# A change to a kernel

A Trainium2 kernel in Tile. Each change is traced through the code before it is run; then its result is given, and at the end why.

## The inputs

The reference program's inputs, by name, type and shape:

~~~text
x: float32 [4, 56, 56, 96]
L0_conv_norm_w: float32 [96]
L0_conv_norm_b: float32 [96]
L0_conv_in_w: float32 [384, 96]
L0_conv_out_w: float32 [96, 192]
L0_conv_ssm_dtw: float32 [4, 192, 12]
L0_conv_ssm_dtb: float32 [4, 192]
L0_conv_ssm_xw: float32 [4, 44, 192]
L0_conv_ssm_Alog: float32 [4, 192, 16]
L0_conv_ssm_D: float32 [4, 192]
L0_conv_dir_w: float32 [4]
L0_conv_norm2_w: float32 [96]
L0_conv_norm2_b: float32 [96]
L0_conv_ffn_w1: float32 [384, 96]
L0_conv_ffn_b1: float32 [384]
L0_conv_ffn_w2: float32 [96, 384]
L0_conv_ffn_b2: float32 [96]
L1_conv_dw_w: float32 [96, 1, 3, 3]
L1_conv_dw_b: float32 [96]
L1_conv_bn1_g: float32 [96]
L1_conv_bn1_b: float32 [96]
L1_conv_bn1_m: float32 [96]
L1_conv_bn1_v: float32 [96]
L1_conv_pw_w: float32 [96, 96]
L1_conv_pw_b: float32 [96]
L1_conv_bn2_g: float32 [96]
L1_conv_bn2_b: float32 [96]
L1_conv_bn2_m: float32 [96]
L1_conv_bn2_v: float32 [96]
L1_conv_ln_g: float32 [96]
L1_conv_ln_b: float32 [96]
L1_conv_in_proj_w: float32 [384, 96]
L1_conv_conv_w: float32 [192, 1, 3, 3]
L1_conv_conv_b: float32 [192]
L1_conv_x_proj_w: float32 [4, 38, 192]
L1_conv_dt_w: float32 [4, 192, 6]
L1_conv_dt_b: float32 [4, 192]
L1_conv_A_logs: float32 [768, 16]
L1_conv_Ds: float32 [768]
L1_conv_out_norm_g: float32 [192]
L1_conv_out_norm_b: float32 [192]
L1_conv_out_proj_w: float32 [96, 192]
L1_conv_fus_w: float32 [96, 192]
L1_conv_fus_b: float32 [96]
L1_conv_fus_ln_g: float32 [96]
L1_conv_fus_ln_b: float32 [96]
L2_attn_Wqkv: float32 [96, 288]
L2_attn_bqkv: float32 [288]
L2_attn_Wff: float32 [96, 96]
L2_attn_bff: float32 [96]
L2_ffn_W1: float32 [384, 96]
L2_ffn_b1: float32 [384]
L2_ffn_W2: float32 [96, 384]
L2_ffn_b2: float32 [96]
L3_attn_Wqkv: float32 [96, 288]
L3_attn_bqkv: float32 [288]
L3_attn_Wff: float32 [96, 96]
L3_attn_bff: float32 [96]
L3_ffn_W1: float32 [384, 96]
L3_ffn_b1: float32 [384]
L3_ffn_W2: float32 [96, 384]
L3_ffn_b2: float32 [96]
~~~

## The kernel

This version passes the check below. Parts that the changes do not touch are left out, as marked.

~~~python
from contextlib import ExitStack
from itertools import chain, cycle
import numpy as np
import concourse.bass as bass
import concourse.tile as tile
from concourse import mybir
from concourse._compat import with_exitstack
from concourse.masks import make_identity
F32 = mybir.dt.float32
F16 = mybir.dt.float16
BF16 = mybir.dt.bfloat16
F8 = mybir.dt.float8e5
AF = mybir.ActivationFunctionType
ALU = mybir.AluOpType
AX = mybir.AxisListType
NB = 4
HS = 56
L = HS * HS
C = 96
DI = 192
NS = 16
NE = 2
NG = 3
NQ = 4
NT = 112
CW = 448
CR = CW // HS
NCW = L // CW
CS = 448
ROW = CS + 2
WIDE = NG * ROW + 2
INNER = slice(2, CS + 2)
NCS = L // CS
RANK = (12, 6)
NW, LATE_NW = 13, 20
NWIN = 5
OWN = ()
OWN_TAIL = ()
SPARE = (0.9, 2.4)
ACT_LIMIT, PE_LIMIT = 4.0, 7.0
BANKS, LATE_BANKS = 2, 4
DEPTH, LATE_DEPTH = 3, 6
WARM, PER_P = 6.8, 1.6
ORDER = (((0, 0), (0, 1), (1, 0), (1, 1)), ((0, 1), (1, 0), (1, 1), (0, 0)))
WD = NE * 128 + NE * C + NE + NE * NQ * NG
EXP_AND_LN = 6
class Cols:
    def __init__(self, rows):
        self.rows, self.parts, self.at, self.n = rows, [], {}, 0
    def add(self, name, a):
        a = np.asarray(a)
        a = a.reshape(a.shape[0], -1)
        if a.shape[0] < self.rows:
            a = np.concatenate([a, np.zeros((self.rows - a.shape[0], a.shape[1]), a.dtype)], 0)
        self.at[name] = (self.n, a.shape[1])
        self.parts.append(a)
        self.n += a.shape[1]
    def array(self):
        return np.ascontiguousarray(np.concatenate(self.parts, 1))
def _in_blocks(w):
    u, z = w[..., :DI], w[..., DI:]
    return np.concatenate([u[..., :128], z[..., :128], u[..., 128:], z[..., 128:]], -1)
def lay_out(i):
    i = {k: np.asarray(v) for k, v in i.items()}
    c96, c128, w96, w128, q96, q128 = Cols(C), Cols(128), Cols(C), Cols(128), Cols(C), Cols(128)
    p0, p1 = "L0_conv_", "L1_conv_"
    for n in ("norm_w", "norm_b", "norm2_w", "norm2_b", "ffn_b2"):
        c96.add("0" + n, i[p0 + n][:, None])
    for n in (
        "dw_b bn1_g bn1_b bn1_m bn1_v pw_b bn2_g bn2_b bn2_m bn2_v ln_g ln_b fus_b fus_ln_g fus_ln_b"
    ).split():
        c96.add("1" + n, i[p1 + n][:, None])
    by_row = lambda w: w.reshape(-1, 32, 3, 3).transpose(2, 1, 0, 3).reshape(C, -1)
    c96.add("1dw_w", by_row(i[p1 + "dw_w"]))
    c96.add("1conv_w", by_row(i[p1 + "conv_w"]))
    for l in "23":
        c96.add(l + "bq", i[f"L{l}_attn_bqkv"][:C, None])
        c96.add(l + "bff", i[f"L{l}_attn_bff"][:, None])
        c96.add(l + "b2", i[f"L{l}_ffn_b2"][:, None])
        c128.add(l + "b1", i[f"L{l}_ffn_b1"].reshape(3, 128).T)
    scan = (
        (i[p0 + "ssm_xw"], i[p0 + "ssm_dtw"], i[p0 + "ssm_dtb"], i[p0 + "ssm_Alog"], i[p0 + "ssm_D"]),
        (
            i[p1 + "x_proj_w"],
            i[p1 + "dt_w"],
            i[p1 + "dt_b"],
            i[p1 + "A_logs"].reshape(4, DI, NS),
            i[p1 + "Ds"].reshape(4, DI),
        ),
    )
    wd = np.zeros((2, 4, 128, WD), np.float32)
    for l, (xw, dw, db, al, dd) in enumerate(scan):
        r = RANK[l]
        for k in range(4):
            t = xw[k].T
            m = np.zeros((128, NE, 2, 64), np.float32)
            cb = np.stack([t[:, r + NS :], t[:, r : r + NS]], -1).reshape(NE, C, 4, NQ, 2)
            m[:C, :, 0, :32] = cb.swapaxes(2, 3).reshape(NE, C, 32).swapaxes(0, 1)
            m[:C, :, 0, 32 : 32 + r] = t[:, :r].reshape(NE, C, r).swapaxes(0, 1)
            m[:, :, 1, :32] = m[:, :, 1, 32:] = m[:, :, 0, :32]
            wt = np.zeros((128, DI), np.float32)
            wt[32 : 32 + r] = dw[k].T
            bias = np.zeros((128, NE), np.float32)
            bias[:C] = db[k].reshape(NE, C).T
            a = al[k].reshape(NE, NG, 32, 4, NQ).transpose(2, 3, 0, 4, 1).reshape(128, -1)
            wd[l, k] = np.concatenate([m.reshape(128, -1), wt, bias, a], 1)
        c128.add(f"{l}D", dd.T.reshape(NE, C, 4).swapaxes(0, 1))
    c128.add("0dir", np.broadcast_to(i[p0 + "dir_w"], (128, 4)))
    c128.add("0b1", i[p0 + "ffn_b1"].reshape(3, 128).T)
    for n, v in (
        ("1conv_b", i[p1 + "conv_b"][:, None]),
        ("1g", i[p1 + "out_norm_g"][:, None]),
        ("1b", i[p1 + "out_norm_b"][:, None]),
    ):
        c128.add(n + "a", v[:128])
        c128.add(n + "b", v[128:])
    w96.add("0in", _in_blocks(i[p0 + "in_w"].T))
    w96.add("1in", _in_blocks(i[p1 + "in_proj_w"].T))
    w96.add("0w1", i[p0 + "ffn_w1"].T)
    w96.add("1pw", i[p1 + "pw_w"])
    f = i[p1 + "fus_w"].T
    w96.add("1fa", f[:C])
    w96.add("1fb", f[C:])
    w96.add("1out", i[p1 + "out_proj_w"])
    w = i[p0 + "out_w"].T
    w128.add("0outa", w[:128])
    w128.add("0outb", w[128:])
    w128.add("0w2", i[p0 + "ffn_w2"].T.reshape(3, 128, C).transpose(1, 0, 2))
    for l in "23":
        w96.add(l + "qkv", i[f"L{l}_attn_Wqkv"])
        w96.add(l + "ff", i[f"L{l}_attn_Wff"])
        q96.add(l + "w1", i[f"L{l}_ffn_W1"].T)
        q128.add(l + "w2", i[f"L{l}_ffn_W2"].T.reshape(3, 128, C).transpose(1, 0, 2))
    bqkv = np.stack([i[f"L{l}_attn_bqkv"] for l in "23"])
    cols = {"c96": c96, "c128": c128, "w96": w96, "w128": w128, "q96": q96, "q128": q128}
    arrays = {"x": np.ascontiguousarray(i["x"]).reshape(NB, L, C), "bqkv": bqkv, "wd": wd}
    arrays.update({k: v.array() for k, v in cols.items()})
    return arrays, {k: v.at for k, v in cols.items()}
class Net:
    def __init__(self, ctx, tc, aps, at, out):
        self.tc, self.nc, self.aps, self.at, self.out = tc, tc.nc, aps, at, out
        pool = lambda name, **kw: ctx.enter_context(tc.tile_pool(name=name, **kw))
        self.const = pool("const", bufs=1)
        self.big = pool("big", bufs=1)
        self.psum = pool("psum", bufs=1, space=bass.MemoryType.PSUM)
        self.dram = pool("dram", bufs=1, space=bass.MemoryType.DRAM)
        self.nw, self.nwin, self.depth, self.banks, self.ring = NW, NWIN, DEPTH, BANKS, None
        self.setup()
        self.dg = None
        self.kept = (0, 0, 0)
        self.ready = set()
        self.live, self.g = [], {}
        self.backlog, self.paced = [0.0, 0.0], False
        self.work, self.tables = 0.0, False
        self.both = self.big.tile([C, NE, L], F32, name="U")
        self.U = [self.both[:, e] for e in range(NE)]
        self.Y = [self.big.tile([C, L], F32, name=f"Y{e}") for e in range(NE)]
        self.wp = pool("work", bufs=2)
        self.scan_pool = ExitStack()
        self.sp = self.scan_pool.enter_context(tc.tile_pool(name="scan", bufs=2))
        self.pool = pool
        d = lambda name, *shape: [self.dram.tile(list(shape), F32, name=f"{name}{i}") for i in range(NB)]
        self.ud, self.zd, self.yd, self.xrd = d("u", DI, L), d("z", DI, L), d("y", DI, L), d("xr", C, L)
        self.xw, self.mw = d("x", C, L + 2 * HS), d("m", DI, L + 2 * HS)
        self.xd, self.md = [[t[:, HS : HS + L] for t in a] for a in (self.xw, self.mw)]
    def late(self):
        self.scan_pool.close()
        self.wp = self.pool("late", bufs=2)
        self.nw, self.nwin, self.depth, self.banks = LATE_NW, LATE_DEPTH + 1, LATE_DEPTH, LATE_BANKS
        tags = (("ps", BANKS), ("da0", 1), ("da1", 1), ("da2", 1), ("pp", 1), ("b", 1), ("y", 1))
        self.ring = cycle([t for t in tags for _ in range(t[1])])
    def ps(self):
        tag, bufs = next(self.ring) if self.ring else ("ps", BANKS)
        return self.psum.tile([128, 512], F32, tag=tag, name=tag, bufs=bufs)
    def w(self, rows=128):
        return self.wp.tile([128, CW], F32, tag="w", name="w", bufs=self.nw)[:rows]
    def par(self, group, name):
        a, n = self.at[group][name]
        return self.tiles[group][:, a : a + n]
    def fold(self, name, w, g=None):
        nc = self.nc
        n = w.shape[1]
        o = self.const.tile([C, n], F32, name=name)
        if g is not None:
            nc.vector.tensor_scalar_mul(o, w, g)
            w = o
        ps = self.ps()
        nc.tensor.matmul(ps[:C, :n], self.avg96, w, start=True, stop=True)
        nc.vector.tensor_tensor(o, w, ps[:C, :n], ALU.subtract)
        return o
    def fold_bias(self, name, w, b, extra=None):
        nc = self.nc
        o = self.const.tile([128, 3], F32, name=name)
        ps = self.ps()
        for m in range(3):
            nc.tensor.matmul(ps[:, m : m + 1], w[:, 128 * m : 128 * m + 128], b, start=True, stop=True)
        if extra is None:
            nc.vector.tensor_copy(o, ps[:, :3])
        else:
            nc.vector.tensor_tensor(o, ps[:, :3], extra, ALU.add)
        return o
    def small(self, name, rows, cols, *terms):
        nc = self.nc
        o = self.const.tile([rows, cols], F32, name=name)
        ps = self.ps()
        for i, (a, b) in enumerate(terms):
            nc.tensor.matmul(ps[:rows, :cols], a, b, start=i == 0, stop=i == len(terms) - 1)
        nc.vector.tensor_copy(o, ps[:rows, :cols])
        return o
    def setup(self):
        nc, tc, const = self.nc, self.tc, self.const
        par = self.par
        self.tiles = {}
        for g in ("c96", "c128", "w128"):
            t = const.tile(list(self.aps[g].shape), F32, name=g)
            nc.scalar.dma_start(t, self.aps[g])
            self.tiles[g] = t
        self.qkv = const.tile([C + 1, 2, 3 * C], F32, name="qkv")
        for n in range(2):
            nc.scalar.dma_start(self.qkv[C : C + 1, n, :], self.aps["bqkv"][n : n + 1, :])
        self.ident = const.tile([128, 128], F32, name="ident")
        make_identity(nc, self.ident)
        self.four = const.tile([128, 32], F32, name="four")
        nc.vector.tensor_reduce(self.four, self.ident.rearrange("p (d s) -> p d s", s=4), AX.X, ALU.add)
        self.three = const.tile([C, 32], F32, name="three")
        nc.vector.tensor_reduce(self.three, self.ident[:C, :C].rearrange("p (y d) -> p d y", y=3), AX.X, ALU.add)
        self.avg96 = const.tile([C, C], F32, name="avg96")
        nc.vector.memset(self.avg96, 1.0 / C)
        self.cen96 = const.tile([C, C], F32, name="cen96")
        nc.vector.tensor_tensor(self.cen96, self.ident[:C, :C], self.avg96, ALU.subtract)
        self.avg192 = const.tile([128, 1], F32, name="avg192")
        nc.vector.memset(self.avg192, 1.0 / DI)
        self.neg192 = const.tile([128, 128], F32, name="neg192")
        nc.vector.memset(self.neg192, -1.0 / DI)
        self.cen192 = const.tile([128, 128], F32, name="cen192")
        nc.vector.tensor_tensor(self.cen192, self.ident, self.neg192, ALU.add)
        self.power = const.tile([128, 4], F32, name="power")
        nc.vector.memset(self.power, -0.5)
        self.eps = {}
        for e in (1e-5, 1e-6):
            self.eps[e] = const.tile([128, 1], F32, name=f"eps{int(1e6 * e + 0.5)}")
            nc.vector.memset(self.eps[e], e)
        self.mask = const.tile([C, 6, 16], F32, name="mask")
# ... lines 244 to 252 left out
        w = const.tile([128, 4], F32, name="wts")
        m = const.tile([128, 1], F32, name="wmax")
# ... lines 255 to 261 left out
        self.cscale = const.tile([128, 4], F32, name="cscale")
# ... lines 263 to 267 left out
        for l in range(2):
            dv = par("c128", f"{l}D")[:C].rearrange("p (e k) -> p e k", e=NE)
            s = const.tile([C, NE], F32, name=f"dsum{l}")
            if l == 0:
                dw = const.tile([C, NE, 4], F32, name="dw")
# ... lines 273 to 275 left out
            g = const.tile([C, NE, C], F32, name=f"skip{l}")
# ... lines 277 to 280 left out
        for n, bias in (("bn1", "1dw_b"), ("bn2", "1pw_b")):
            s = const.tile([C, 1], F32, name=n + "s")
            t = const.tile([C, 1], F32, name=n + "t")
            nc.scalar.activation(s, par("c96", f"1{n}_v"), AF.Sqrt, bias=self.eps[1e-5][:C])
            nc.vector.reciprocal(s, s)
            nc.vector.tensor_tensor(s, s, par("c96", f"1{n}_g"), ALU.mult)
            nc.vector.tensor_tensor(t, par("c96", bias), par("c96", f"1{n}_m"), ALU.subtract)
            nc.vector.tensor_tensor(t, t, s, ALU.mult)
            nc.vector.tensor_tensor(t, t, par("c96", f"1{n}_b"), ALU.add)
            bn[n] = (s, t)
        self.bn1 = bn["bn1"]
        self.w1q = const.tile([C, 2, 3, 128], F8, name="w1q")
        self.w2q = const.tile([128, 2, 3, C], F8, name="w2q")
        self.b1q = const.tile([128, 2, 3], F32, name="b1q")
        self.b2q = const.tile([C, 2], F32, name="b2q")
        with tc.tile_pool(name="stage", bufs=1) as st:
            self.sel = const.tile([128, NQ, 128], BF16, name="sel")
            parts = st.tile([128, 128], F32, name="parts")
# ... lines 299 to 306 left out
            self.minus = const.tile([128, 64], BF16, name="minus")
            nc.vector.tensor_scalar(self.minus[64:], self.ident[64:, 64:], -1.0, None, ALU.mult)
            self.zeros = const.tile([128, 2 * HS], BF16, name="zeros")
            nc.vector.memset(self.zeros, 0.0)
            t = st.tile([C, 2, 3, 128], F32, name="q96")
            nc.scalar.dma_start(t.rearrange("p l m f -> p (l m f)"), self.aps["q96"])
            nc.vector.tensor_copy(self.w1q, t, saturate=False)
            t = st.tile([128, 2, 3, C], F32, name="q128")
            nc.scalar.dma_start(t.rearrange("p l m f -> p (l m f)"), self.aps["q128"])
            nc.vector.tensor_copy(self.w2q, t, saturate=False)
            for n, l in enumerate("23"):
                t = st.tile([128, 3], F8, name="b1s")
                nc.vector.tensor_copy(t, par("c128", l + "b1"), saturate=False)
                nc.vector.tensor_copy(self.b1q[:, n, :], t)
                t = st.tile([C, 1], F8, name="b2s")
                nc.vector.tensor_copy(t, par("c96", l + "b2"), saturate=False)
                nc.vector.tensor_copy(self.b2q[:, n : n + 1], t)
            t = st.tile(list(self.aps["w96"].shape), F32, name="w96")
# ... lines 325 to 337 left out
            self.wff = const.tile([C, 2, C], F32, name="wff")
            self.wqt = const.tile([C, 2, C], F32, name="wqt")
            for n, l in enumerate("23"):
                f = st.tile([C, 3 * C], F32, name="qkvf")
# ... lines 342 to 350 left out
            t = st.tile([C, C], F32, name="pws")
# ... lines 352 to 357 left out
            for n, s in (("a", slice(0, 128)), ("b", slice(128, DI))):
                rows = s.stop - s.start
                y = self.small("wy" + n, rows, C, (out[:, s], par("w96", "1fb")))
                for l, p in ((self.wyg, "1g"), (self.wyb, "1b")):
                    t = const.tile([rows, C], F32, name="w" + p + n)
                    nc.vector.tensor_scalar_mul(t, y, par("c128", p + n)[:rows])
                    l.append(t)
    def in_order(self, a, orient, lo, n):
        a = a.rearrange("p (h w) -> p w h" if orient else "p (h w) -> p h w", w=HS)
        return a[:, lo // HS : (lo + n) // HS, :]
    def pp(self):
        return self.psum.tile([128, 512], F32, tag="pp", name="pp", bufs=1)[:, :CS]
    def project_step(self, ch, e):
        if e == 0:
            ch.ps = self.pp()
        self.nc.tensor.matmul(
            ch.ps.rearrange("p (a b) -> p a b", b=HS), ch.par.wx[:, e],
            self.in_order(self.U[e], ch.orient, ch.c * CS, CS), start=e == 0, stop=e == NE - 1,
        )
    def parameters(self, ch):
        nc, sp = self.nc, self.sp
        if ch.step == 0:
            self.p = p = Step()
            wd = sp.tile([128, WD], F32, name="wd")
# ... lines 382 to 388 left out
            p.na = sp.tile([128, NE, NQ, NG], F32, name="na")
            p.carry = sp.tile([128, NE, NQ, NG], F32, name="carry")
        ch.par = self.p
    def inputs(self, ch):
        if ch.first:
            assert (ch.l, ch.i) in self.ready
            for n in range(NCS)[:: -1 if ch.rev else 1]:
                a = slice(n * CS, (n + 1) * CS)
                for e in range(NE):
                    self.nc.sync.dma_start(self.U[e][:, a], self.ud[ch.i][C * e : C * e + C, a])
    def rows(self, ch):
        nc, sp, p = self.nc, self.sp, ch.par
        if ch.step == 0:
            na = p.na.rearrange("p e q g -> p (e q g)")
            nc.scalar.activation(na, p.alog, AF.Exp)
            nc.scalar.mul(na, na, -1.0)
        ch.cf = sp.tile([128, CS], F32, name="cf", bufs=3)
        if ch.l == 0:
            nc.scalar.activation(ch.cf, ch.ps, AF.Copy, scale=self.cscale[:, ch.k : ch.k + 1])
        else:
            nc.scalar.copy(ch.cf, ch.ps)
    def step_size(self, ch, e):
        rows = slice(32, 32 + RANK[ch.l])
        ch.pd = self.pp()[:C]
        self.nc.tensor.matmul(ch.pd, ch.par.wt[rows, C * e : C * e + C], ch.cf[rows], start=True, stop=True)
    def softplus(self, ch, e):
        scalar = self.nc.scalar
        if e == 0:
            ch.dtc = self.shifted(C, NE, "dtc", 1)
        scalar.activation(ch.dtc[:, e], ch.pd, AF.Exp, bias=ch.par.dtb[:, e : e + 1])
        if e == NE - 1:
            scalar.activation(ch.dtc, ch.dtc, AF.Ln, bias=1.0)
    def shifted(self, rows, n, name, bufs=2):
        t = self.sp.tile([rows, 2 + n * CS], F32, name=name, bufs=bufs)
        return t[:, 2:].rearrange("p (n t) -> p n t", t=CS)
    def times_u(self, ch):
        ch.duc = self.sp.tile([C, NE, CS], F32, name="duc", bufs=1)
        u = self.both.rearrange("p e (h w) -> p e w h" if ch.orient else "p e (h w) -> p e h w", w=HS)
        lo = ch.c * CS // HS
        in_rows = lambda t: t.rearrange("p e (a b) -> p e a b", b=HS)
        self.nc.gpsimd.tensor_tensor(in_rows(ch.duc), in_rows(ch.dtc), u[:, :, lo : lo + CS // HS], ALU.mult)
    def park(self, t):
        d = self.dram.tile([NE, 32, NG, CS], F32, tag="dd", name="dd", bufs=6)
        for g in range(NG):
            self.nc.sync.dma_start(d[:, :, g].rearrange("e d t -> d e t"), t[32 * g : 32 * g + 32])
        return d
    def spread(self, t, d):
        rows = d.rearrange("d g t -> d (g t)").unsqueeze(1).to_broadcast([32, 4, NG * CS])
        self.nc.sync.dma_start(t.rearrange("p g t -> p (g t)"), rows)
    def spread_dt(self, ch, e):
        ch.dt.append(self.sp.tile([128, NG, CS], F32, name="dt"))
        self.spread(ch.dt[e], ch.dtd[e])
    def spread_du(self, ch, e):
        ch.du.append(self.shifted(128, NG, "du"))
        self.spread(ch.du[e], ch.dud[e])
    def groups(self, t, at):
        return t[:, at : at + NG * ROW].rearrange("p (g t) -> p g t", t=ROW)
    def fetch(self, ch, q):
        t = self.sp.tile([128, 2, CS], F32, name="cb", bufs=5)
        rows = ch.cd[8 * q : 8 * q + 8].rearrange("(s k) t -> s (k t)", k=2)
        self.nc.sync.dma_start(
            t.rearrange("p k t -> p (k t)"), rows.unsqueeze(0).to_broadcast([32, 4, 2 * CS])
        )
        ch.cb.append(t)
    def prepare(self, ch, o):
# ... lines 454 to 458 left out
        elif o == -9:
            ch.cd = self.dram.tile([2 * NS, CS], F32, tag="cd", name="cd", bufs=3)
# ... lines 461 to 474 left out
    def prepare_on_scalar(self, ch, o):
        if o == -10:
            self.rows(ch)
        elif o in (-9, -8):
            part = slice(64 if o == -9 else 96, 128)
            self.nc.scalar.copy(ch.cf[part], ch.ps[part])
        elif o in (-7, -6):
            self.softplus(ch, o + 7)
    def on_tensor(self, ch, o):
        for e in self.projected(ch, o):
            self.project_step(ch, e)
        if o in (-10, -9):
            self.less(ch, 64 if o == -10 else 96)
        elif o in (-8, -7):
            self.step_size(ch, o + 8)
    def projected(self, ch, o):
        return () if o not in (-12, -11) else (o + 12,) if not ch.first else (0, 1) if o == -11 else ()
    def less(self, ch, at):
        self.nc.tensor.matmul(
            ch.ps[at:], self.minus[at:, at - 64 :], self.upper(ch.cf[at:]), start=False, stop=True, skip_group_check=True
        )
    def spread_b(self, ch, q):
        ps = self.psum.tile([128, 512], F32, tag="b", name="b", bufs=1)[:, :CS]
        self.nc.tensor.matmul(ps, self.sel[:, q], self.upper(ch.cf), start=True, stop=True)
        return ps
    def upper(self, x):
        return x.bitcast(BF16).rearrange("p (t h) -> p t h", h=2)[:, :, 1]
    def scans(self):
# ... lines 503 to 519 left out
        da = [self.psum.tile([128, 512], F32, name=f"da{g}")[:, : CS + 4] for g in range(NG)]
        for t in da:
            nc.vector.memset(t, 0.0)
        def steps(n):
            return [(ch, n - per * j) for j, ch in enumerate(chunks[max(0, n // per) : n // per + 3], max(0, n // per))]
        def ahead(n):
            for ch, o in steps(n):
                self.on_tensor(ch, o)
# ... lines 528 to 533 left out
        def decay(n, g):
            if n < len(rounds):
                ch, e, q = rounds[n]
                nc.scalar.activation(da[g][:, INNER], ch.dt[e][:, g], AF.Exp, scale=ch.par.na[:, e, q, g : g + 1])
        def column(t, at):
            return t[:, at : at + 2 * ROW + 1 : ROW]
        def carried(n):
            if n < len(rounds):
                ch, e, q = rounds[n]
                hs[n] = sp.tile([128, WIDE], F32, name="h", bufs=3)
                if not ch.step:
                    return
                nc.scalar.copy(column(hs[n], ROW if ch.rev else 1), ch.par.carry[:, e, q])
        def kept(n):
            ch, e, q = rounds[n]
            if ch.step < NCS - 1:
                nc.scalar.copy(ch.par.carry[:, e, q], column(hs[n], 2 if ch.rev else CS + 1))
        def own(n):
            ch, e, q = rounds[n]
            return NQ * e + q in (OWN_TAIL if ch.l and ch.i else OWN)
        hs, bs = {}, {}
        def tokens(t):
            return self.groups(t, 2)[:, :, :CS]
        def begin(n):
            if n < len(rounds):
                ch, e, q = rounds[n]
                bs[n] = self.spread_b(ch, q)
                if not own(n):
                    nc.gpsimd.tensor_tensor(tokens(hs[n])[:, 2], ch.du[e][:, 2], ch.cb[q][:, 1], ALU.mult)
        def products(n):
            ch, e, q = rounds[n]
            for g in range(3 if own(n) else 2):
                nc.vector.tensor_tensor(tokens(hs[n])[:, g], ch.du[e][:, g], bs[n], ALU.mult)
        def scan(n, g):
            ch, e, q = rounds[n]
            c = 1 if ch.step else 0
            way = slice(CS + 1 + c, 1, -1) if ch.rev else slice(2 - c, CS + 2)
            h = hs[n][:, g * ROW :]
            nc.vector.tensor_tensor_scan(h[:, way], da[g][:, way], h[:, way], 0.0, ALU.mult, ALU.add)
# ... lines 573 to 580 left out
        for n, (ch, e, q) in enumerate(rounds):
# ... lines 582 to 611 left out
            hc = sp.tile([128, NG, CS], F32, name="hc", bufs=3)
# ... lines 613 to 621 left out
    def keep_busy(self, q):
        if q:
            self.add_zeros(int(max(0.0, WARM - self.work) + 0.5))
        self.work = 0.0
    def add_zeros(self, n):
        for _ in range(n):
            self.nc.tensor.matmul(self.y[:C], self.zeros[:, :C], self.some, start=False, stop=False)
    def add_up(self, ch, e, q, hc):
        nc = self.nc
        if q == 0:
            self.y = self.psum.tile([128, 512], F32, tag="y", name="y", bufs=1)[:, :CS]
            o = self.y[:C].rearrange("p (a b) -> p a b", b=HS)
            a, w = (self.U[e], self.skip[ch.l][:, e]) if ch.skip else (self.Y[e], self.ident[:C, :C])
            nc.tensor.matmul(o, w, self.in_order(a, ch.orient, ch.c * CS, CS), start=True, stop=False)
            self.add_zeros(2)
        for n, g in enumerate((0, 1, 2, 2)):
            nc.tensor.matmul(
                self.y[32 * n : 32 * n + 32], self.four, hc[:, g], start=n == 3, stop=n == 3 or q == NQ - 1,
            )
    def keep_sums(self, ch, e, q):
        y = self.in_order(self.Y[e], ch.orient, ch.c * CS, CS)
        self.nc.scalar.copy(y, self.y[:C].rearrange("p (a b) -> p a b", b=HS))
        if ch.n < 3:
            return
        s = slice(ch.c * CS, (ch.c + 1) * CS) if ch.orient == 0 else slice(0, L)
        if ch.orient == 0 or ch.last:
            self.nc.sync.dma_start(self.yd[ch.i][C * e : C * e + C, s], self.Y[e][:, s])
        if e == NE - 1:
            self.kept = (ch.l, ch.i, ch.step + 1)
    def factor(self, *x):
        xc = self.ps()[:C, :CW]
        for n, t in enumerate(x):
            self.nc.tensor.matmul(xc, self.cen96, t, start=n == 0, stop=n == len(x) - 1)
        return xc
    def exp_and_ln(self):
        scalar = self.nc.scalar
        scalar.add_instruction(
            mybir.InstLoadActFuncSet(
                name=self.nc.get_next_instruction_name(), engine=mybir.EngineType.Activation, act_func_set_id=EXP_AND_LN
            )
        )
    def squares(self, xc):
        sq = self.w(xc.shape[0])
        self.nc.scalar.activation(sq, xc, AF.Square)
        return sq
    def spread_factor(self, eps, *terms):
        nc = self.nc
        ps = self.ps()
        blocks = [slice(q * NT, (q + 1) * NT) for q in range(4)]
        for q, b in enumerate(blocks):
            for n, (sq, avg) in enumerate(terms):
                nc.tensor.matmul(ps[:NT, q : q + 1], sq[:, b], avg, start=n == 0, stop=n == len(terms) - 1)
        rs = self.wp.tile([NT, 4], F32, name="rs", bufs=12)
        if not self.tables:
            yield "F0 a.3"
            nc.scalar.activation(rs, ps[:NT, :4], AF.Identity, bias=self.eps[eps][:NT])
            nc.gpsimd.tensor_tensor(rs, rs, self.power[:NT], ALU.pow)
            yield "C1 p2.4"
        else:
            yield "F1 a.6"
            nc.scalar.activation(rs, ps[:NT, :4], AF.Ln, bias=self.eps[eps][:NT])
            nc.scalar.activation(rs, rs, AF.Exp, scale=-0.5)
            yield "C1 p2.4"
        ps = self.ps()[:C, :CW]
        for q, b in enumerate(blocks):
            nc.tensor.matmul(
                ps[:, b], rs[:, q : q + 1].to_broadcast([NT, C]), self.ident[:NT, :NT], start=True, stop=True
            )
        return ps
    def normed(self, eps, x, held, out=None):
        xc = self.factor(x)
        yield "F0 a.5"
        sq = self.squares(xc)
        yield "C1 p1"
        f = yield from self.spread_factor(eps, (sq, self.avg96[:, :1]))
        yield f"C{held}"
        out = self.w(C) if out is None else out
        self.nc.vector.tensor_tensor(out, x, f, ALU.mult)
        return out
    def project(self, l, i, xr, s):
# ... lines 702 to 705 left out
        ps = []
# ... lines 707 to 715 left out
        nc.scalar.activation(t[1][:64], ps[1][:64], AF.Identity, bias=b[:64, 2:3])
        yield "C1 p1.3"
        p = self.ps()[:, :CW]
        nc.tensor.matmul(p, self.in_w[l][:, :128], xr, start=True, stop=True)
        yield "F0 a.6"
        nc.sync.dma_start(self.zd[i][:128, s], t[0])
        nc.sync.dma_start(self.zd[i][128:, s], t[1][64:])
        nc.sync.dma_start(d[128:, s], t[1][:64])
        t = self.w()
        nc.scalar.activation(t, p, AF.Identity, bias=b[:, 0:1])
        yield "C0"
        nc.sync.dma_start(d[:128, s], t)
    def get(self, d, rows, s):
        t = self.w(rows)
        self.nc.sync.dma_start(t, d[:, s])
        return t
    def diagonals(self, w):
        t = self.wp.tile([C, 2 * NG, 3, 32], F32, name="dg", bufs=1)
        out = []
        for n in range(w.shape[1] // 3):
            for x in range(3):
                self.nc.gpsimd.tensor_scalar_mul(t[:, n, x], self.three, w[:, 3 * n + x : 3 * n + x + 1])
                yield "F0"
            out.append(t[:, n])
        return out
    def conv(self, diag, parts):
        for n, x in enumerate((1, 0, 2)):
            dx = x - 1
            x0, x1 = max(0, -dx), min(HS, HS - dx)
            for block, win, ps, r0, rows in parts:
                o = ps.rearrange("p (a b) -> p a b", b=HS)
                self.nc.tensor.matmul(
                    o[:, :, x0:x1], diag[block][:, x], win[:, block % 2, r0 : r0 + rows, x0 + dx : x1 + dx],
                    start=n == 0, stop=n == 2,
                )
    def window(self, d, block, c, n=2):
        t = self.wp.tile([C, 2, CR, HS], F32, name="win", bufs=self.nwin)
        rows = d[32 * block : 32 * block + 32 * n].rearrange("(b r) t -> r b t", r=32)
        for y in range(3):
            a = (c * CR + y) * HS
            self.nc.sync.dma_start(
                t[32 * y : 32 * y + 32, :n].rearrange("p b u v -> p b (u v)"), rows[:, :, a : a + CW]
            )
        return t
    def overlap(self, part, n, depth=9, ready=lambda c: True):
        live, c = [], 0
        while live or c < n:
            if self.slot == "C" and c < n and len(self.live) < min(depth, self.depth) and ready(c):
                live.append([part(c), "C0", 0])
                self.live.append(live[-1])
                c += 1
            chosen = []
            for g in live:
                place, *times = g[1].split()
                new = int(place[1:])
                times = {t[0]: float(t[1:]) for t in times}
                act, pe = times.get("a", 0.0), times.get("p", 0.0)
                held = sum(h[2] for h in self.live) - g[2] + new
                if place[0] == self.slot and held <= self.banks and self.room(act, pe):
                    self.spend(act, pe)
                    g[2] = new
                    chosen.append((act, len(chosen), g))
            for act, n_, g in sorted(chosen):
                g[1] = next(g[0], None)
                if g[1] is None:
                    live.remove(g)
                    self.live.remove(g)
            yield
    def spend(self, act, pe):
        self.work += PER_P * pe
        self.backlog = [a + b for a, b in zip(self.backlog, (act, pe))]
    def half_round(self):
        self.backlog = [max(0.0, a - b) for a, b in zip(self.backlog, SPARE)]
    def room(self, act, pe):
        a, p = self.backlog
        return not self.paced or (act == 0 or a + act <= ACT_LIMIT) and (pe == 0 or p + pe <= PE_LIMIT)
    def load(self, i):
        nc = self.nc
        def part(c):
            s = slice(c * CW, (c + 1) * CW)
            t = self.w(NT)[:, : 4 * C].rearrange("q (t c) -> q t c", t=4)
            nc.sync.dma_start(t, self.aps["x"][i, s].rearrange("(t q) c -> q t c", q=NT))
            yield "C0"
            yield "C1 p2.6"
            ps = self.ps()[:C, :CW]
            for q in range(4):
                nc.tensor.transpose(ps[:, q * NT : (q + 1) * NT], t[:, q, :], self.ident[:NT, :NT])
            yield "F0 a.5"
            x = self.w(C)
            nc.scalar.copy(x, ps)
            yield "C1 p1.3"
            nc.sync.dma_start(self.xd[i][:, s], x)
            xr = yield from self.normed(1e-6, x, 0)
            yield from self.project(0, i, xr, s)
        yield from self.overlap(part, NCW)
        self.ready.add((0, i))
    def middle(self, i):
# ... lines 813 to 817 left out
        par = self.par
        w2 = par("w128", "0w2").rearrange("p (m c) -> p m c", m=3)
        def part(c):
            s = slice(c * CW, (c + 1) * CW)
            d, z = self.yd[i], self.zd[i]
            ya, yb, za, zb = self.get(d[:128], 128, s), self.get(d[128:], 64, s), self.get(z[:128], 128, s), self.get(z[128:], 64, s)
            x = self.get(self.xd[i], C, s)
            yield "C0"
            yield "C0"
            nc.gpsimd.tensor_tensor(ya, ya, za, ALU.mult)
            nc.gpsimd.tensor_tensor(yb, yb, zb, ALU.mult)
            yield "C1 p2.6"
            ps = self.ps()[:C, :CW]
            nc.tensor.matmul(ps, par("w128", "0outa"), ya, start=True, stop=False)
            nc.tensor.matmul(ps, par("w128", "0outb")[:64], yb, start=False, stop=True)
            yield "C1 p1.3"
            nc.vector.tensor_tensor(x, x, ps, ALU.add)
            xr = yield from self.normed(1e-6, x, 1)
            g, ps = [], [self.ps()[:, :CW]]
            nc.tensor.matmul(ps[0], self.w1[:, :128], xr, start=True, stop=True)
            yield "F0 a3.2"
            g.append(self.w())
            nc.scalar.activation(g[0], ps[0], AF.Gelu, bias=self.b1[:, :1])
            self.exp_and_ln()
            yield "C2 p2.6"
            for m in (1, 2):
                ps.append(self.ps()[:, :CW])
                nc.tensor.matmul(ps[m], self.w1[:, m * 128 : (m + 1) * 128], xr, start=True, stop=True)
            yield "F0 a3.8"
            for m in (1, 2):
                g.append(self.w())
                nc.scalar.activation(g[m], ps[m], AF.Gelu, bias=self.b1[:, m : m + 1])
            self.exp_and_ln()
            yield "C1 p3.9"
            ps = self.ps()[:C, :CW]
            for m in range(3):
                nc.tensor.matmul(ps, w2[:, m, :], g[m], start=m == 0, stop=m == 2)
            yield "C1 p1.3"
            nc.vector.scalar_tensor_tensor(x, ps, par("c96", "0ffn_b2"), x, ALU.add, ALU.add)
            nc.sync.dma_start(self.xd[i][:, s], x)
            xr = yield from self.normed(1e-5, x, 0)
            yield from self.project(1, i, xr, s)
        yield from self.overlap(part, NCW)
        if self.dg is None:
            self.dg = yield from self.run(self.diagonals(par("c96", "1conv_w")))
        dg = self.dg
        def convolve(c):
            s = slice(c * CW, (c + 1) * CW)
            wins = [self.window(self.mw[i], n, c) for n in (0, 2)]
            yield "C0"
            yield "C1 p4"
            ps = self.ps()[:, :CW]
            self.conv(dg, [(n, wins[n // 2], ps[32 * n : 32 * n + 32], 0, CR) for n in range(4)])
            win = self.window(self.mw[i], 4, c)
            yield "F0 a3.2"
            t = self.w()
            nc.scalar.activation(t, ps, AF.Silu, bias=par("c128", "1conv_ba"))
            self.exp_and_ln()
            yield "C1 p2"
            ps = self.ps()
            o = [ps[64 * h : 64 * h + 64, : CW // 2] for h in range(2)]
            self.conv(
                dg,
                [(4 + n, win, o[h][32 * n : 32 * n + 32], h * CR // 2, CR // 2) for h in range(2) for n in range(2)],
            )
            nc.sync.dma_start(self.ud[i][:128, s], t)
            yield "F0 a3.4"
            t = self.w(64)
            for h in range(2):
                nc.scalar.activation(
                    t[:, h * CW // 2 : (h + 1) * CW // 2], o[h], AF.Silu, bias=par("c128", "1conv_bb")[:64]
                )
            self.exp_and_ln()
            yield "C0"
            nc.sync.dma_start(self.ud[i][128:, s], t)
        yield from self.overlap(convolve, NCW, 2)
        self.ready.add((1, i))
    def run(self, part):
        got = []
        def whole(_):
            yield "C1"
            got.append((yield from part))
        yield from self.overlap(whole, 1)
        return got[0]
    def fuse(self, i):
        nc = self.nc
        par = self.par
        if len(self.dg) > NG:
            self.dg = yield from self.run(self.diagonals(par("c96", "1dw_w")))
        dg = self.dg
        def part(c):
            s = slice(c * CW, (c + 1) * CW)
            d, z = self.yd[i], self.zd[i]
            za, zb = self.get(z[:128], 128, s), self.get(z[128:], 64, s)
            wins = [self.window(self.xw[i], n, c, min(2, NG - n)) for n in (0, 2)]
            yield "C0"
            yield "C1 p4"
            ps = self.ps()[:C, :CW]
            self.conv(dg, [(n, wins[n // 2], ps[32 * n : 32 * n + 32], 0, CR) for n in range(NG)])
            ya, yb = self.get(d[:128], 128, s), self.get(d[128:], 64, s)
            yield "F0 a.7"
            fo = self.w(C)
            nc.scalar.activation(fo, ps, AF.Relu, bias=self.bn1[1], scale=self.bn1[0])
            yield "C1 p3.9"
            ps = self.ps()[:C, :CW]
            nc.tensor.matmul(ps, self.wc, fo, start=True, stop=False)
            nc.tensor.matmul(ps, self.wyb[0], za, start=False, stop=False)
            nc.tensor.matmul(ps, self.wyb[1], zb, start=False, stop=True)
            yield "F0 a.6"
            nc.scalar.activation(fo, ps, AF.Identity, bias=self.bf)
            yield "C1 p2.6"
            pa = self.ps()[:, :CW]
            nc.tensor.matmul(pa, self.cen192, ya, start=True, stop=False)
            nc.tensor.matmul(pa, self.neg192[:64], yb, start=False, stop=True)
            yield "F1 a.5"
            sa = self.squares(pa)
            yield "C1 p2.6"
            nc.vector.tensor_tensor(za, za, pa, ALU.mult)
            pb = self.ps()[:64, :CW]
            nc.tensor.matmul(pb, self.neg192[:, :64], ya, start=True, stop=False)
            nc.tensor.matmul(pb, self.cen192[:64, :64], yb, start=False, stop=True)
            yield "F1 a.5"
            nc.scalar.activation(yb, pb, AF.Square)
            yield "C1 p1.5"
            nc.vector.tensor_tensor(zb, zb, pb, ALU.mult)
            f = yield from self.spread_factor(1e-5, (sa, self.avg192), (yb, self.avg192[:64]))
            yield "F0 a.5"
            rs = self.w(C)
            nc.scalar.copy(rs, f)
            yield "C1 p2.6"
            ps = self.ps()[:C, :CW]
            nc.tensor.matmul(ps, self.wyg[0], za, start=True, stop=False)
            nc.tensor.matmul(ps, self.wyg[1], zb, start=False, stop=True)
            yield "C1 p2.6"
            nc.vector.tensor_tensor(rs, rs, ps, ALU.mult)
            xc = self.factor(fo, rs)
            yield "F0 a1.1"
            sq = self.squares(xc)
            nc.scalar.activation(fo, xc, AF.Copy, scale=par("c96", "1fus_ln_g"))
            yield "C1 p1"
            f = yield from self.spread_factor(1e-5, (sq, self.avg96[:, :1]))
            yield "C1"
            nc.vector.tensor_tensor(fo, fo, f, ALU.mult)
            x = self.get(self.xd[i], C, s)
            yield "C0"
            nc.gpsimd.tensor_tensor(x, fo, x, ALU.add)
            yield "F0 a.5"
            nc.scalar.activation(x, x, AF.Identity, bias=par("c96", "1fus_ln_b"))
            yield "C1 p1.3"
            nc.sync.dma_start(self.md[i][:C, s], x)
            yield from self.gram(0, i, c, x, s)
        yield from self.overlap(part, NCW, ready=lambda c: self.kept >= (1, i, c + 1))
    def attend(self, i):
        nc = self.nc
        par = self.par
        for n in range(2):
            wq, bq = yield from self.run(self.attention(n, self.g.pop(i)))
            def ffn(c):
                s = slice(c * CW, (c + 1) * CW)
                d = self.md[i][:C]
                x, xr = self.get(d, C, s), self.get(self.xrd[i], C, s)
                yield "C0"
                yield "C1 p1.3"
                ps = self.ps()[:C, :CW]
                nc.tensor.matmul(ps, wq, xr, start=True, stop=True)
                yield "C1 p1.3"
                nc.vector.scalar_tensor_tensor(x, ps, bq, x, ALU.add, ALU.add)
                xc = self.factor(x)
# ... lines 986 to 988 left out
                nc.scalar.copy(xs, xc)
                yield "C1 p1"
                f = yield from self.spread_factor(1e-5, (sq, self.avg96[:, :1]))
                yield "C1 p.6"
                xq = self.wp.tile([C, CW], F8, name="xq", bufs=self.depth)
                nc.vector.tensor_tensor(xq, xs, f, ALU.mult, saturate=False)
                hq = self.wp.tile([128, 3, CW], F8, name="hq", bufs=self.depth)
                def relu(m, ps):
                    h = self.wp.tile([128, CW], F16, name="h", bufs=2)
                    nc.scalar.copy(h, ps)
                    nc.scalar.activation(h, h, AF.Relu, bias=self.b1q[:, n, m : m + 1])
                    nc.scalar.activation(hq[:, m], h, AF.Copy, saturate=False)
# ... lines 1001 to 1017 left out
                y = self.wp.tile([C, CW], F16, name="yq", bufs=self.depth - 1)
# ... lines 1019 to 1039 left out
    def gram(self, n, i, c, x, s):
        nc = self.nc
        xr = self.wp.tile([C + 1, CW], F32, name="xra", bufs=self.depth)
# ... lines 1043 to 1046 left out
        ps = self.ps()
# ... lines 1048 to 1053 left out
        ps = self.ps()[:m, :m]
        for q in range(4):
            a = t[:NT, q * m : (q + 1) * m]
            nc.tensor.matmul(ps, a, a, start=q == 0, stop=q == 3)
        yield "C0"
        if c == 0:
            self.g[i] = self.wp.tile([m, m], F32, name="gram", bufs=3)
# ... lines 1061 to 1063 left out
    def attention(self, n, g):
        nc = self.nc
        m = C + 1
        def step(rows, *terms):
            ps = self.ps()[:rows, :C]
            nc.tensor.matmul(ps, *terms, start=True, stop=True)
            o = self.wp.tile([m, C], F32, tag="at", name="at", bufs=2)[:rows]
            return ps, o
        ps, gv = step(m, g, self.qkv[:, n, 2 * C :])
        yield "C1"
        nc.vector.tensor_copy(gv, ps)
        ps, kv = step(C, gv, self.qkv[:, n, C : 2 * C])
        yield "C1"
        nc.vector.tensor_tensor(kv, ps, self.mask.rearrange("p a b -> p (a b)"), ALU.mult)
        ps, p = step(C, kv, self.wff[:, n])
# ... lines 1079 to 1081 left out
        ps = self.ps()[:C, :1]
        nc.tensor.matmul(ps, p, self.par("c96", l + "bq"), start=True, stop=True)
        yield "C1"
        bq = self.wp.tile([C, 1], F32, name="bq", bufs=2)
        nc.vector.tensor_tensor(bq, ps, self.par("c96", l + "bff"), ALU.add)
        ps, _ = step(C, self.wqt[:, n], p)
        yield "C0"
        wq = self.wp.tile([C, C], F32, name="wq", bufs=2)
        nc.vector.tensor_copy(wq, ps)
# ... lines 1091 to 1094 left out
def tile_net(ctx: ExitStack, tc: tile.TileContext, aps, at, out):
    net = Net(ctx, tc, aps, at, out)
    def go_on(lanes):
        return [lane for lane in lanes if next(lane, lane) is not lane]
    def alone(lanes):
        net.slot, net.paced = "C", False
        while lanes:
            lanes = go_on(lanes)
            net.slot = "CF"[net.slot == "C"]
    alone([net.load(0)])
    beside = [
        [net.load(1), net.load(2), net.load(3)], [net.middle(0)], [net.middle(1)], [net.middle(2)], [net.middle(3)],
        [net.fuse(0), net.attend(0)], [net.fuse(1), net.attend(1)], [net.fuse(2), net.attend(2)],
    ]
    rounds = 4 * NCS * NE * NQ
    E = mybir.EngineType
    with tc.manual_schedule(engines={E.PE, E.Activation, E.DVE, E.Pool}):
        net.exp_and_ln()
        lanes = []
        for slot, n, r in net.scans():
            p, u = divmod(n, rounds)
            net.slot, net.paced = slot, True
            if slot == "C" and u == 2 and p < 8:
                assert p > 5 or not lanes
                lanes.append(chain(*beside[p]))
                if p == 7:
                    lanes.insert(0, chain(net.fuse(3), net.attend(3)))
            if n > 1 and p < 8:
                lanes = go_on(lanes)
    net.late()
    alone(lanes)
def kernel(**inputs):
    import concourse.bacc as _bacc
    from concourse.bass_utils import run_bass_kernel_spmd as _run
    shape, dtype = inputs["x"].shape, inputs["x"].dtype
    data, at = lay_out(inputs)
    nc = _bacc.Bacc("TRN2", target_bir_lowering=False, num_devices=1, dynamic_dma_scratch_size=4096)
    arrays, aps = {}, {}
    for name, a in data.items():
        arrays[f"in_{name}_dram"] = a
        aps[name] = nc.dram_tensor(
            f"in_{name}_dram", a.shape, mybir.dt.from_np(a.dtype), kind="ExternalInput"
        ).ap()
    out = nc.dram_tensor("out_0_dram", (NB, L, C), mybir.dt.from_np(dtype), kind="ExternalOutput").ap()
    with tile.TileContext(nc) as tc:
        tile_net(tc, aps, at, out)
    r = _run(nc, [arrays], core_ids=[0])
    return r.results[0]["out_0_dram"].reshape(shape)
~~~

## The check

Each version is built for the chip and then run in the instruction-level simulator with its race detector on. The run must end, and the outputs must be finite and agree with the reference within bounds. A version can fail by a data race, a semaphore race, a deadlock, NaN or inf, wrong values, a read of memory that it has not written, or a refusal by the build. The simulator fills memory that was never written with NaN and refuses most reads of bytes that still belong to an earlier tile. Tile gives a tile its slot at its first write; tiles of one tag take their slots in the order in which the code first writes them, while other ready work may be reordered; a deadlock over slots is found when the kernel is built.

## Change 1, to the kernel above

~~~diff
--- before.py
+++ after.py
@@ -71,8 +71,7 @@
     ).split():
         c96.add("1" + n, i[p1 + n][:, None])
     by_row = lambda w: w.reshape(-1, 32, 3, 3).transpose(2, 1, 0, 3).reshape(C, -1)
-    c96.add("1dw_w", by_row(i[p1 + "dw_w"]))
-    c96.add("1conv_w", by_row(i[p1 + "conv_w"]))
+    c96.add("1conv_w", by_row(np.concatenate([np.reshape(i[p1 + n], (-1, 9)) for n in ("conv_w", "dw_w")])))
     for l in "23":
         c96.add(l + "bq", i[f"L{l}_attn_bqkv"][:C, None])
         c96.add(l + "bff", i[f"L{l}_attn_bff"][:, None])
@@ -161,6 +160,7 @@
         self.pool = pool
         d = lambda name, *shape: [self.dram.tile(list(shape), F32, name=f"{name}{i}") for i in range(NB)]
         self.ud, self.zd, self.yd, self.xrd = d("u", DI, L), d("z", DI, L), d("y", DI, L), d("xr", C, L)
+        self.fd = d("f", C, L)
         self.xw, self.mw = d("x", C, L + 2 * HS), d("m", DI, L + 2 * HS)
         self.xd, self.md = [[t[:, HS : HS + L] for t in a] for a in (self.xw, self.mw)]
     def late(self):
@@ -730,7 +730,7 @@
         self.nc.sync.dma_start(t, d[:, s])
         return t
     def diagonals(self, w):
-        t = self.wp.tile([C, 2 * NG, 3, 32], F32, name="dg", bufs=1)
+        t = self.wp.tile([C, 3 * NG, 3, 32], F32, name="dg", bufs=1)
         out = []
         for n in range(w.shape[1] // 3):
             for x in range(3):
@@ -745,7 +745,7 @@
             for block, win, ps, r0, rows in parts:
                 o = ps.rearrange("p (a b) -> p a b", b=HS)
                 self.nc.tensor.matmul(
-                    o[:, :, x0:x1], diag[block][:, x], win[:, block % 2, r0 : r0 + rows, x0 + dx : x1 + dx],
+                    o[:, :, x0:x1], diag[block][:, x], win[:, r0 : r0 + rows, x0 + dx : x1 + dx],
                     start=n == 0, stop=n == 2,
                 )
     def window(self, d, block, c, n=2):
@@ -867,7 +867,7 @@
             yield "C0"
             yield "C1 p4"
             ps = self.ps()[:, :CW]
-            self.conv(dg, [(n, wins[n // 2], ps[32 * n : 32 * n + 32], 0, CR) for n in range(4)])
+            self.conv(dg, [(n, wins[n // 2][:, n % 2], ps[32 * n : 32 * n + 32], 0, CR) for n in range(4)])
             win = self.window(self.mw[i], 4, c)
             yield "F0 a3.2"
             t = self.w()
@@ -878,7 +878,7 @@
             o = [ps[64 * h : 64 * h + 64, : CW // 2] for h in range(2)]
             self.conv(
                 dg,
-                [(4 + n, win, o[h][32 * n : 32 * n + 32], h * CR // 2, CR // 2) for h in range(2) for n in range(2)],
+                [(4 + n, win[:, n], o[h][32 * n : 32 * n + 32], h * CR // 2, CR // 2) for h in range(2) for n in range(2)],
             )
             nc.sync.dma_start(self.ud[i][:128, s], t)
             yield "F0 a3.4"
@@ -899,22 +899,18 @@
             got.append((yield from part))
         yield from self.overlap(whole, 1)
         return got[0]
-    def fuse(self, i):
-        nc = self.nc
-        par = self.par
-        if len(self.dg) > NG:
-            self.dg = yield from self.run(self.diagonals(par("c96", "1dw_w")))
-        dg = self.dg
+    def branch(self, i):
+        nc = self.nc
         def part(c):
             s = slice(c * CW, (c + 1) * CW)
-            d, z = self.yd[i], self.zd[i]
+            z = self.zd[i]
+            wins = [self.window(self.xw[i], n, c, min(2, NG - n)) for n in (0, 2)]
             za, zb = self.get(z[:128], 128, s), self.get(z[128:], 64, s)
-            wins = [self.window(self.xw[i], n, c, min(2, NG - n)) for n in (0, 2)]
             yield "C0"
             yield "C1 p4"
             ps = self.ps()[:C, :CW]
-            self.conv(dg, [(n, wins[n // 2], ps[32 * n : 32 * n + 32], 0, CR) for n in range(NG)])
-            ya, yb = self.get(d[:128], 128, s), self.get(d[128:], 64, s)
+            parts = [(2 * NG + n, wins[n // 2][:, n % 2], ps[32 * n : 32 * n + 32], 0, CR) for n in range(NG)]
+            self.conv(self.dg, parts)
             yield "F0 a.7"
             fo = self.w(C)
             nc.scalar.activation(fo, ps, AF.Relu, bias=self.bn1[1], scale=self.bn1[0])
@@ -925,6 +921,19 @@
             nc.tensor.matmul(ps, self.wyb[1], zb, start=False, stop=True)
             yield "F0 a.6"
             nc.scalar.activation(fo, ps, AF.Identity, bias=self.bf)
+            yield "C0"
+            nc.sync.dma_start(self.fd[i][:, s], fo)
+        yield from self.overlap(part, NCW, 2)
+    def fuse(self, i):
+        nc = self.nc
+        par = self.par
+        def part(c):
+            s = slice(c * CW, (c + 1) * CW)
+            d, z = self.yd[i], self.zd[i]
+            za, zb = self.get(z[:128], 128, s), self.get(z[128:], 64, s)
+            ya, yb = self.get(d[:128], 128, s), self.get(d[128:], 64, s)
+            fo = self.get(self.fd[i], C, s)
+            yield "C0"
             yield "C1 p2.6"
             pa = self.ps()[:, :CW]
             nc.tensor.matmul(pa, self.cen192, ya, start=True, stop=False)
@@ -1103,7 +1112,7 @@
             net.slot = "CF"[net.slot == "C"]
     alone([net.load(0)])
     beside = [
-        [net.load(1), net.load(2), net.load(3)], [net.middle(0)], [net.middle(1)], [net.middle(2)], [net.middle(3)],
+        [net.load(1), net.load(2), net.load(3)], [net.middle(0), net.branch(0)], [net.middle(1), net.branch(1)], [net.middle(2), net.branch(2)], [net.middle(3), net.branch(3)],
         [net.fuse(0), net.attend(0)], [net.fuse(1), net.attend(1)], [net.fuse(2), net.attend(2)],
     ]
     rounds = 4 * NCS * NE * NQ
~~~

### Trace

1. The diff, in order.
- `lay_out`: columns `1dw_w` and `1conv_w` of `c96` become one `1conv_w` made from 192+96 channels.
- `__init__`: four DRAM tiles `f0..f3`, [96, 3136].
- `diagonals`: SBUF tile `dg` goes from [C, 6, 3, 32] to [C, 9, 3, 32].
- `conv`: the caller now picks the block with `[:, n]`; both convolve callers are adjusted.
- New `branch(i)`: windows of `xw[i]`, `za`/`zb`, depthwise conv, `wc`/`wyb` matmuls, store to `fd[i]`; depth 2; tags `w`, `win`, `ps`.
- `fuse(i)`: loses that work and its `dg` rebuild. It loads `za, zb, ya, yb, fo` (five `w` tiles) before its first yield.
- `beside`: `branch(i)` follows `middle(i)`.

2. Weights. Concatenation gives [288, 9]. `reshape(-1, 32, 3, 3)` gives 9 blocks, transposed to (3, 32, 9, 3) and flattened to [96, 27]. `diagonals` runs n = 0..8 with `w.shape[1] // 3` = 9. Blocks 0..5 are conv_w and 6..8 are dw_w. `branch` uses `2 * NG + n` = 6, 7, 8. The mapping is right.

3. Window indexing. Formerly `win[:, block % 2, ...]`. First convolve call: n = 0..3 uses `wins[n // 2][:, n % 2]`, the same block. Second call: block 4+n has parity n, so `win[:, n]` matches. Branch: n = 2 takes `wins[1][:, 0]`, and that window was loaded with `min(2, NG - n)` = 1 block at index 0. The outputs stay at partitions 0, 32 and 64, each quadrant having its own start.

4. Space. `dg` grows by 1152 bytes per partition, to 3456. Approximate bytes: big 50176; work about 62100 (13 `w` = 23296, 5 `win` = 17920, `dg` 3456, `xra` 5376, `hq` 4032, the rest small); scan about 88500; visible and inferred constants about 21400. This gives about 222200. The active size of 229376 less the kernel's own 4096 of scratch is 225280. Part of the constants and of `parameters` is not printed, so the total cannot be closed exactly, but the visible lines do not show an overflow.

5. Data read by `branch(i)`. `xd[i]` is last written by `nc.sync.dma_start(self.xd[i][:, s], x)` in `middle(i)`, whose overlap ends before `branch(i)` begins. `zd[i]` is written by `project(1, i, ...)` in the same overlap. `self.dg` is set in `middle(0)`. The halo rows of `xw` are written in a line not printed; nothing between `middle(i)` and the old place in `fuse` shows such a write. `fd[i]` receives [96, 448] for c = 0..6, 3136 columns, before `fuse(i)` reads it.

6. Do the lanes finish in time for `assert p > 5 or not lanes`? A phase has 224 rounds, so about 448 half-rounds if C and F alternate, with ACT room near 403. Middle plus convolve costs roughly 146 on ACT over seven chunks, and `branch` adds 7 × 1.3 = 9.1, plus PE 7 × 7.9 = 55 against about 1075. The diagonals add nine F slots once. No failure visible here.

7. `branch` slots at depth 2: `w` tiles are `za, zb, fo`, so six against 13; windows are four against five. `ps` holds one bank per part. No cycle.

8. `fuse` slots. `NW` = 13 and `DEPTH` = 3 hold until `late()`. `fuse(0)` runs in phase 5, inside the manual schedule of PE, Activation, DVE and Pool. Can 13 slots carry three parts with five tiles each at entry? `overlap` starts one part per C slot while `len(self.live) < min(depth, self.depth)`, and runs it to its first yield in the same call. `ready` asks for `self.kept >= (1, 0, c + 1)`; phase 4 has by then stored nearly all steps of (1, 0), so c = 0, 1, 2 are open. By C slot:
- C slot 0: part 0 writes tiles 1..5 (`za0 zb0 ya0 yb0 fo0`), then waits at `yield "C0"`.
- C slot 1: part 0 passes to `yield "C1 p2.6"` without an instruction. Part 1 writes tiles 6..10.
- C slot 2: part 0 issues `pa0` (reads `ya0`, `yb0`). Part 2 writes tiles 11..15.
- Next F slot: `sa = self.squares(pa)` takes tile 16.

So 15 tiles are asked for while none has had its last access.

9. Is this the same as `middle`, which also loads five tiles? There, at C slot 2, part 0 (earlier in the list, equal act) first issues `ya*za` and `yb*zb`, which are the last reads of `za0` and `zb0`. Part 2 then brings the count to 3+5+5 = 13, exactly `NW`. In `fuse` nothing has been finished at that point, so the cases differ. The old `fuse` loaded only `za, zb` at entry and the rest after the conv step, which the two-bank limit staggers.

10. Can tiles 14 (`yb2`) and 15 (`fo2`) get slots from later instructions?
- `ya0`: its last read is `pb0`. `ps` has two slots: `pa0` has one and `pb0` takes the other, so `pb0` can run. That frees one slot, which tile 14 takes.
- `yb0`: needs `nc.scalar.activation(yb, pb, AF.Square)`, behind `sa0` in ACT's fixed order, and then `spread_factor`.
- `za0`, `zb0`: also read by the `wyg` matmuls, after `spread_factor` has used `sa0` and the later tile `rs`.
- `fo0`: read in `self.factor(fo, rs)`, later still.
- `ya1`, `ya2`: last read by `pb1`, `pb2`. `pa1` needs a `ps` slot. `pa0`'s slot is held until `sa0` is computed from it, and `pb0`'s until ACT squares it. Both wait for ACT.
- The remaining tiles of parts 1 and 2 are read later than these.

11. The cycle: `fo2` (tile 15) needs a released slot. Every remaining release needs ACT to pass `squares(pa0)`. That instruction first-writes `sa0` (tile 16), which may take a slot only after tile 15. The 13 holders are `za0 zb0 yb0 fo0`, five of part 1, and `za2 zb2 ya2 yb2`. The manual schedule keeps the code's order on ACT, so no later ACT instruction can go around it. Would pacing rescue it? A PE or ACT delay holds part 0 back, while the part starts have no pacing test, so a delay only makes it worse.

12. Weighing. Weights, indices, `fd`, the branch slots and phase lengths hold on the printed lines, and space looks close but sufficient. The slot cycle in `fuse(0)` follows from 3 × 5 = 15 against 13, with only one slot recoverable, on any order the scheduler may choose. The forecast is a deadlock over `w` slots, found when the kernel is built.

Verdict before the run: it deadlocks (chance of passing: 6 in 100).

### Result

The version deadlocked.

~~~text
DeadlockException: Deadlock detected!
Tile ps_39540 (needed by I-39541, InstMatmult from kernel.py::939) is waiting for a slot of tag 'ps' (without tag= or offset=, a tile's tag is its name) of pool 'psum' (bufs=2); all of that tag's slots are held by ps_39497, ps_39537.
Tile w_39508 (needed by I-39509, InstDMACopy from kernel.py::730) is waiting for a slot of tag 'w' (without tag= or offset=, a tile's tag is its name) of pool 'work' (bufs=13); all of that tag's slots are held by w_39414, w_39416, w_39420, w_39422, w_39456, w_39458, w_39460, w_39462, w_39464, w_39500, w_39502, w_39504, w_39506.
Tile cb_39601 (needed by I-39602, InstDMACopy from kernel.py::449) is waiting for a slot of tag 'cb' (without tag= or offset=, a tile's tag is its name) of pool 'scan' (bufs=5); all of that tag's slots are held by cb_39279, cb_39306, cb_39340, cb_39522, cb_39554.
Tile du_39646 (needed by I-39647, InstDMACopy from kernel.py::437) is waiting for a slot of tag 'du' (without tag= or offset=, a tile's tag is its name) of pool 'scan' (bufs=2); all of that tag's slots are held by du_39336, du_39520.
Tile dt_39648 (needed by I-39649, InstDMACopy from kernel.py::437) is waiting for a slot of tag 'dt' (without tag= or offset=, a tile's tag is its name) of pool 'scan' (bufs=2); all of that tag's slots are held by dt_39338, dt_39480.
Tile wd_43090 (needed by I-43091, InstDMACopy from kernel.py::382) is waiting for a slot of tag 'wd' (without tag= or offset=, a tile's tag is its name) of pool 'scan' (bufs=2); all of that tag's slots are held by wd_38894, wd_41030.
If the tiles on a line above must be live at the same time, raise bufs= for their tag or give some of them another tag.
  line 1148, in kernel: with tile.TileContext(nc) as tc:
~~~

## Trying a fix

Steps 8 to 11 found it. `w_39508` is `fo2`; of part 0 only `ya0` (39418) left the 13 holders, and `ps_39497` waits for ACT. Each load must sit near its use: staging all three, unlike moving `fo` alone, also covers aligned parts; a cap covers `LATE_DEPTH`.

~~~diff
--- before.py
+++ after.py
@@ -931,7 +931,5 @@
             s = slice(c * CW, (c + 1) * CW)
             d, z = self.yd[i], self.zd[i]
-            za, zb = self.get(z[:128], 128, s), self.get(z[128:], 64, s)
             ya, yb = self.get(d[:128], 128, s), self.get(d[128:], 64, s)
-            fo = self.get(self.fd[i], C, s)
             yield "C0"
             yield "C1 p2.6"
@@ -939,4 +937,5 @@
             nc.tensor.matmul(pa, self.cen192, ya, start=True, stop=False)
             nc.tensor.matmul(pa, self.neg192[:64], yb, start=False, stop=True)
+            za, zb = self.get(z[:128], 128, s), self.get(z[128:], 64, s)
             yield "F1 a.5"
             sa = self.squares(pa)
@@ -958,4 +957,5 @@
             nc.tensor.matmul(ps, self.wyg[0], za, start=True, stop=False)
             nc.tensor.matmul(ps, self.wyg[1], zb, start=False, stop=True)
+            fo = self.get(self.fd[i], C, s)
             yield "C1 p2.6"
             nc.vector.tensor_tensor(rs, rs, ps, ALU.mult)
@@ -976,5 +976,5 @@
             nc.sync.dma_start(self.md[i][:C, s], x)
             yield from self.gram(0, i, c, x, s)
-        yield from self.overlap(part, NCW, ready=lambda c: self.kept >= (1, i, c + 1))
+        yield from self.overlap(part, NCW, 3, ready=lambda c: self.kept >= (1, i, c + 1))
     def attend(self, i):
         nc = self.nc
~~~

A `fuse` part now holds at most five `w` tiles while it has a bank and three while it has none. Two banks give 5 + 5 + 3 = 13, and three parts in `late` need at most 15 of 20. No tile grows. The remaining risks are the left-out `gram` and `attend` lines, whose parts share the slots, the space total that step 4 left open, and a fault in the later phases that the deadlock hid. Chance of passing: 80 in 100.

The patched version passed the check.

The run confirms that the patched version builds and passes the simulator; it was not run on a chip. The patch cures the fault. It gives up the early loads of `za`, `zb` and `fo`, and up to three of six overlapping parts in `late`. "Each load must sit near its use" is too strong: moving `fo` alone makes entry plus `sa` 12 + 1 = 13, which fits the 13 slots at that point. The cap and the `za, zb` hunk were not tested alone.

## Why change 1 failed

The deciding rule is the stated one: tiles of one tag get slots in the order of their first writes, and under the manual schedule ACT keeps the code's order. A load that waits for a slot therefore holds back the first write of `sa`. Before the change a part of `fuse` took two `w` tiles at entry, and loaded `ya, yb` only after the conv step, which the bank limit staggers.

On a chip. The build stops while the instructions are being ordered, so no program exists and nothing reaches a chip.

The trace in hindsight. The trace's forecast was right. Steps 8, 10 and 11 decided it. Step 9's contrast with `middle` holds as well: two products there end `za0` and `zb0` before the third part enters.

Steps 4 and 6 rested on left-out lines (`parameters`, `project`), step 5 left the halo writes open, and step 8's readiness of c = 0, 1, 2 rests on `scans`. The patched version keeps the larger `dg`, the merged weights, `branch` and the phase assertion, so its pass settles the doubts about space, halo rows, branch slots and phase length for the check.

To carry over. When loads are moved to the entry of a part that several overlapping generators run, multiply the tiles taken before the first release by the parts that can enter, add the next tile that an in-order engine must first write, and compare the sum with that tag's `bufs`. A second consumer with the same entry count may be safe only because it finishes tiles earlier.
